# Feature-major operands for layers 0 and 1 made by transposing DMAs of 16-bit planes through DRAM instead of TensorE transposes

A Trainium2 kernel in Tile, reviewed for correctness before it was run.

## The reference

~~~python
import numpy as np
import jax
import jax.numpy as jnp
def _softmax(x, axis=-1):
    return jax.nn.softmax(x, axis=axis)
def _gelu(x):
    return jax.nn.gelu(x, approximate=True)
def _silu(x):
    return jax.nn.silu(x)
def _sigmoid(x):
    return jax.nn.sigmoid(x)
def _layernorm(x, axis=-1, eps=1e-5):
    m = jnp.mean(x, axis=axis, keepdims=True)
    v = jnp.var(x, axis=axis, keepdims=True)
    return (x - m) / jnp.sqrt(v + eps)
def _scatter_add(tgt, idx, src, axis=0):
    return tgt.at[idx].add(src)
def _segment_sum(src, seg, n):
    return jax.ops.segment_sum(src, seg, n)
kernel_name = 'mk_adj_preln_d4_adj_64_1405c8'
def setup_inputs(seed: int = 0):
    np.random.seed(seed)
    _w = jnp.asarray
    def _rec_inputs():
        import jax
        import jax.numpy as jnp
        _gk = jax.random.key(seed)
        x = -0.0002928 + 1 * jax.random.normal(jax.random.fold_in(_gk, 1), (8, 2048, 64), jnp.float32)
        _a = jax.random.bernoulli(jax.random.fold_in(_gk, 2), 0.00390625, (2048, 2048))
        _a = jnp.logical_or(_a, jnp.swapaxes(_a, -1, -2))
        _a = jnp.logical_or(_a, jnp.eye(2048, dtype=bool))
        _af = _a.astype(jnp.float32)
        _af = _af / jnp.maximum(_af.sum(-1, keepdims=True), 1.0)
        adj = _af
        return x, adj
    x, adj = _rec_inputs()
    def _L0_gnn_setup():
        import jax, jax.numpy as jnp
        import numpy as np
        key = jax.random.key(seed)
        ks = jax.random.split(key, 5)
        B, N, IN, OUT, K, D = (32, 2048, 64, 64, 3, 16)
        x = jax.random.normal(ks[0], (B, N, IN), dtype=jnp.float32)
        A = jax.random.uniform(ks[1], (N, N), dtype=jnp.float32)
        A = A / jnp.sum(A, axis=-1, keepdims=True)
        embedding = jax.random.normal(ks[2], (N, D), dtype=jnp.float32) * 0.3
        weight = jax.random.normal(ks[3], (D, K, IN, OUT), dtype=jnp.float32) * 0.1
        bias = jax.random.normal(ks[4], (D, OUT), dtype=jnp.float32) * 0.1
        return {'x': x, 'A': A, 'embedding': embedding, 'weight': weight, 'bias': bias}
    _L0_gnn_all = _L0_gnn_setup()
    _L0_gnn_in = {k: v for k, v in _L0_gnn_all.items() if k in ('embedding', 'weight', 'bias', )}
    del _L0_gnn_all
    def _L1_gnn_setup():
        import jax, jax.numpy as jnp
        import numpy as np
        MAX_STEPS = 3
        key = jax.random.key(seed)
        ks = jax.random.split(key, 7)
        B, N, D = (1, 8192, 64)
        return {'causal_vars': jax.random.normal(ks[0], (B, N, D), dtype=jnp.float32), 'adj_matrix': jax.random.uniform(ks[1], (N, N), dtype=jnp.float32), 'intervention_value': jax.random.normal(ks[2], (B, D), dtype=jnp.float32), 'W1': jax.random.normal(ks[3], (D, 2 * D), dtype=jnp.float32) * (1.0 / np.sqrt(2 * D)), 'b1': jax.random.normal(ks[4], (D,), dtype=jnp.float32) * 0.01, 'W2': jax.random.normal(ks[5], (D, D), dtype=jnp.float32) * (1.0 / np.sqrt(D)), 'b2': jax.random.normal(ks[6], (D,), dtype=jnp.float32) * 0.01, 'intervention_idx': 0}
    _L1_gnn_all = _L1_gnn_setup()
    _L1_gnn_in = {k: v for k, v in _L1_gnn_all.items() if k in ('intervention_value', 'W1', 'b1', 'W2', 'b2', )}
    del _L1_gnn_all
    def _L2_gnn_setup():
        import jax, jax.numpy as jnp
        import numpy as np
        B, N, F_DIM, OUT_DIM = (1, 16384, 64, 64)
        INV_SQRT2 = 1.0 / np.sqrt(2.0)
        key = jax.random.key(seed)
        k = jax.random.split(key, 6)
        x = jax.random.normal(k[0], (B, N, F_DIM), dtype=jnp.float32)
        adj = jax.random.uniform(k[1], (N, N), dtype=jnp.float32) * (1.0 / N)
        w_nl = jax.random.normal(k[2], (F_DIM, 2), dtype=jnp.float32) * 0.5
        b_nl = jax.random.normal(k[3], (F_DIM,), dtype=jnp.float32) * 0.1
        w_out = jax.random.normal(k[4], (OUT_DIM, F_DIM), dtype=jnp.float32) * (1.0 / np.sqrt(F_DIM))
        b_out = jax.random.normal(k[5], (OUT_DIM,), dtype=jnp.float32) * 0.1
        return {'x': x, 'adj': adj, 'w_nl': w_nl, 'b_nl': b_nl, 'w_out': w_out, 'b_out': b_out}
    _L2_gnn_all = _L2_gnn_setup()
    _L2_gnn_in = {k: v for k, v in _L2_gnn_all.items() if k in ('w_nl', 'b_nl', 'w_out', 'b_out', )}
    del _L2_gnn_all
    def _L3_gnn_setup():
        import jax, jax.numpy as jnp
        import numpy as np
        B, N, C = (4, 4096, 64)
        ALPHA = 0.2
        THRESHOLD = 0.5
        NEG_INF = -9000000000000000.0
        key = jax.random.key(seed)
        k1, k2, k3 = jax.random.split(key, 3)
        inp = jax.random.normal(k1, (B, N, C), dtype=jnp.float32)
        adj = jax.random.uniform(k2, (N, N), dtype=jnp.float32)
        bound = 1.414 * float(np.sqrt(6.0 / (2 * C + 1)))
        a = jax.random.uniform(k3, (2 * C, 1), dtype=jnp.float32, minval=-bound, maxval=bound)
        return {'input': inp, 'adj': adj, 'a': a}
    _L3_gnn_all = _L3_gnn_setup()
    _L3_gnn_in = {k: v for k, v in _L3_gnn_all.items() if k in ('a', )}
    del _L3_gnn_all
    return {
        "x": x,
        "adj": adj,
        "L0_gnn_embedding": _L0_gnn_in["embedding"],
        "L0_gnn_weight": _L0_gnn_in["weight"],
        "L0_gnn_bias": _L0_gnn_in["bias"],
        "L1_gnn_intervention_value": _L1_gnn_in["intervention_value"],
        "L1_gnn_W1": _L1_gnn_in["W1"],
        "L1_gnn_b1": _L1_gnn_in["b1"],
        "L1_gnn_W2": _L1_gnn_in["W2"],
        "L1_gnn_b2": _L1_gnn_in["b2"],
        "L2_gnn_w_nl": _L2_gnn_in["w_nl"],
        "L2_gnn_b_nl": _L2_gnn_in["b_nl"],
        "L2_gnn_w_out": _L2_gnn_in["w_out"],
        "L2_gnn_b_out": _L2_gnn_in["b_out"],
        "L3_gnn_a": _L3_gnn_in["a"],
    }
def reference(x, adj, L0_gnn_embedding, L0_gnn_weight, L0_gnn_bias, L1_gnn_intervention_value, L1_gnn_W1, L1_gnn_b1, L1_gnn_W2, L1_gnn_b2, L2_gnn_w_nl, L2_gnn_b_nl, L2_gnn_w_out, L2_gnn_b_out, L3_gnn_a):
    import jax
    import jax.numpy as jnp
    def _L0_gnn_ref(x, A, embedding, weight, bias):
        import jax, jax.numpy as jnp
        import numpy as np
        K = weight.shape[1]
        N = A.shape[-2]
        w = jnp.einsum('nd,dkio->nkio', embedding, weight)
        b = jnp.einsum('nd,do->no', embedding, bias)
        As = [jnp.eye(N, dtype=x.dtype)]
        if K > 1:
            As.append(A)
        for _ in range(2, K):
            As.append(2.0 * (A @ As[-1]) - As[-2])
        A_stack = jnp.stack(As, 0)
        x_g = jnp.einsum('knm,bmc->bnkc', A_stack, x)
        out = jnp.einsum('bnki,nkio->bno', x_g, w)
        return out + b
    def _L1_gnn_ref(causal_vars, adj_matrix, intervention_value, W1, b1, W2, b2, intervention_idx):
        import jax, jax.numpy as jnp
        import numpy as np
        MAX_STEPS = 3
        v = causal_vars.at[:, intervention_idx].set(intervention_value)
        for _ in range(MAX_STEPS):
            effects = jnp.einsum('nm,bmd->bnd', adj_matrix, v)
            h = jnp.concatenate([v, effects], axis=-1)
            h = jax.nn.relu(jnp.einsum('bnk,dk->bnd', h, W1) + b1)
            v = jnp.einsum('bnk,dk->bnd', h, W2) + b2
        return v
    def _L2_gnn_ref(x, adj, w_nl, b_nl, w_out, b_out):
        import jax, jax.numpy as jnp
        import numpy as np
        B, N, F_DIM, OUT_DIM = (1, 16384, 64, 64)
        INV_SQRT2 = 1.0 / np.sqrt(2.0)
        agg = jnp.einsum('ij,bjf->bif', adj, x)
        c = jnp.asarray(INV_SQRT2, dtype=agg.dtype)
        wave = jnp.stack([agg * c, agg * c], axis=-1)
        agg_nl = jnp.einsum('bnfk,fk->bnf', wave, w_nl) + b_nl
        out = jnp.einsum('bnf,of->bno', agg_nl, w_out) + b_out
        return out
    def _L3_gnn_ref(input, adj, a):
        import jax, jax.numpy as jnp
        import numpy as np
        B, N, C = (4, 4096, 64)
        ALPHA = 0.2
        THRESHOLD = 0.5
        NEG_INF = -9000000000000000.0
        h = input
        a1 = a[:C, 0]
        a2 = a[C:, 0]
        s1 = h @ a1
        s2 = h @ a2
        e = s1[:, :, None] + s2[:, None, :]
        e = jnp.where(e > 0, e, ALPHA * e)
        mask = adj[None, :, :] > THRESHOLD
        att = jnp.where(mask, e, NEG_INF)
        att = jax.nn.softmax(att, axis=2)
        h_prime = jnp.einsum('bij,bjc->bic', att, h)
        return jax.nn.elu(h_prime)
    h = jnp.maximum(_layernorm(x, axis=-1), 0.0)
    x = x + _L0_gnn_ref(h, adj, L0_gnn_embedding, L0_gnn_weight, L0_gnn_bias)
    h = jnp.maximum(_layernorm(x, axis=-1), 0.0)
    x = x + _L1_gnn_ref(h, adj, L1_gnn_intervention_value, L1_gnn_W1, L1_gnn_b1, L1_gnn_W2, L1_gnn_b2, 0)
    h = jnp.maximum(_layernorm(x, axis=-1), 0.0)
    x = x + _L2_gnn_ref(h, adj, L2_gnn_w_nl, L2_gnn_b_nl, L2_gnn_w_out, L2_gnn_b_out)
    h = jnp.maximum(_layernorm(x, axis=-1), 0.0)
    x = x + _L3_gnn_ref(h, adj, L3_gnn_a)
    return x
~~~

## The kernel before

This version passed the check below.

Parts that the change does not touch are left out, as marked.

~~~python
from contextlib import ExitStack, nullcontext
import concourse.bass as bass
import concourse.tile as tile
from concourse import mybir
from concourse.masks import make_identity
from concourse._compat import with_exitstack
F32 = mybir.dt.float32
F32R = mybir.dt.float32r
BF16 = mybir.dt.bfloat16
I32 = mybir.dt.int32
U8 = mybir.dt.uint8
AF = mybir.ActivationFunctionType
ALU = mybir.AluOpType
AX = mybir.AxisListType
EPS = 1e-5
ALPHA = 0.2
THRESHOLD = 0.5
INV_SQRT2 = 2.0 ** -0.5
KR, QE, CAP = 80.0, 50.0, 26.0
def kernel_body(tc: tile.TileContext, *args):
    nc = tc.nc
    with tc.tile_pool(name="flagp", bufs=1) as flagp:
        flag = flagp.tile([1, 1], I32, name="flag")
        uniform_path(tc, flag, *args)
        other = nc.values_load(flag[0:1, 0:1], min_val=0, max_val=1)
        with tc.If(other > 0):
            general_path(tc, *args)
@with_exitstack
def uniform_path(
# ... lines 30 to 36 left out
    bias: bass.AP,
    iv: bass.AP,
    w1: bass.AP,
    b1: bass.AP,
# ... lines 41 to 48 left out
):
    nc = tc.nc
    P = 128
    B, N, C = x.shape
    NP = B // 2
    NCH = N // P
    NB = N // 512
    D, K = weight.shape[0], weight.shape[1]
    DG = 512 // C
    G2 = 2 * NCH
    dram = ctx.enter_context(tc.tile_pool(name="dram", bufs=1, space=bass.MemoryType.DRAM))
    pro, prx = ExitStack(), ExitStack()
    psums = [pro.enter_context(tc.tile_pool(name="psump", bufs=1, space=bass.MemoryType.PSUM))]
    consts = ctx.enter_context(tc.tile_pool(name="consts", bufs=1))
    adjp = ctx.enter_context(tc.tile_pool(name="adjp", bufs=1))
    small = ctx.enter_context(tc.tile_pool(name="small", bufs=2))
    work = ctx.enter_context(tc.tile_pool(name="work", bufs=2))
    BT = adjp.tile([P, NCH, N], F32R, name="BT")
    xs = [dram.tile([P, NCH, 2 * C], F32, name=f"xs{p}") for p in range(NP)]
    hs = [dram.tile([P, NCH, 2 * C], F32, name=f"hs{p}") for p in range(NP)]
    crowD = dram.tile([1, N], F32, name="crowD")
    biasD = dram.tile([P, NCH, C], F32, name="biasD")
    t1D = dram.tile([P, N], F32, name="t1D")
    MD = dram.tile([N, N], BF16, name="MD")
    def bank(tag, name):
        return psums[-1].tile([P, 512], F32, tag=tag, name=name)
    def keep_warm(tag, times):
        warm = bank(tag, "warm")
        for _ in range(times):
            nc.tensor.matmul(warm[:, :P], ones, ones, start=True, stop=True)
    def block(tag, name, bufs):
        return work.tile([P, 4, 2 * C], F32, tag=tag, name=name, bufs=bufs)
    ident = consts.tile([P, P], F32, name="ident")
    nc.gpsimd.memset(ident, 0.0)
    order = [nc.gpsimd.affine_select(
        out=ident, in_=ident, compare_op=ALU.not_equal, fill=1.0, base=0,
        pattern=[[-1, P]], channel_multiplier=1,
    )]
    ones = consts.tile([P, P], F32, name="ones")
    nc.vector.memset(ones, 1.0)
    mhalf = consts.tile([P, 8], F32, name="mhalf")
    nc.gpsimd.memset(mhalf, -0.5)
    def part(nb):
        return slice(4 * nb, 4 * nb + 4)
    def rows_of(a, m):
# ... lines 94 to 98 left out
    def nodes(acc):
        return acc.rearrange("p j f -> p (j f)").rearrange("p (e j c) -> p j e c", e=2, c=C)
    def load_x(layer, p, nb, queue=nc.sync):
        acc = block("acc", f"acc_{layer}_{p}_{nb}", 2)
        fill_x(acc, layer, p, nb, queue)
        return acc
    def fill_x(acc, layer, p, nb, queue=nc.sync):
        if layer == 0:
            return queue.dma_start(runs(acc), runs_of(x, p, nb))
        return queue.dma_start(acc, xs[p][:, part(nb), :])
    def load_h(p, nb, name, pool):
        t = pool.tile([P, 4, 2 * C], F32, tag="hb", name=f"hb_{name}", bufs=2 if lastp else 3)
        (nc.sync if lastp else nc.scalar).dma_start(t, hs[p][:, part(nb), :])
        return t
    def load_crow(nb, name, tag="crow"):
        t = work.tile([P, 512], F32, tag=tag, name=f"crow_{name}", bufs=2)
        nc.sync.dma_start(t, crowD[:, nb * 512:(nb + 1) * 512].to_broadcast([P, 512]))
        return t
    def groups(t):
        return t.rearrange("p j (b c) -> p (j b) c", b=2)
    def split(t):
# ... lines 120 to 126 left out
    def norm_stages(xt, name, done, out_):
        z = block("z", f"z_{name}", 3)
        g = groups(z)
        mean = small.tile([P, 8], F32, name="mean")
        nc.vector.tensor_reduce(each(mean), nodes(xt), axis=AX.X, op=ALU.add)
        for e in range(2):
            firsts.append(nc.vector.scalar_tensor_tensor(
                split(z)[:, :, e], each(mean)[:, :, e, None].to_broadcast([P, 4, C]), -1.0 / C,
                nodes(xt)[:, :, e], op0=ALU.mult, op1=ALU.add
            ))
        sq = block("sq", f"sq_{name}", 1)
        squares.append(nc.scalar.activation(sq, z, AF.Square))
        yield
        var = small.tile([P, 8], F32, name="var", bufs=3)
        nc.vector.tensor_reduce(var, groups(sq), axis=AX.X, op=ALU.add)
        variances.append(
            nc.vector.tensor_scalar(var, var, 1.0 / C, EPS, op0=ALU.mult, op1=ALU.add)
        )
        rstd = small.tile([P, 8], F32, name="rstd", bufs=3)
        powers.append(nc.gpsimd.tensor_tensor(rstd, var, mhalf, op=ALU.pow))
        yield
        h = z if out_ is None else out_
        scales.append(nc.vector.scalar_tensor_tensor(
            groups(h), g, 0.0, rstd[:, :, None].to_broadcast([P, 8, C]), op0=ALU.max, op1=ALU.mult
        ))
        done(h)
        yield
    def norm_relu(xt, name, done, out_=None):
        n = norm_stages(xt, name, done, out_)
        next(n)
        pending.append([n, 2])
    def go_on():
        with tc.issue_after(ahead.pop().ins) if ahead else nullcontext():
            for e in list(pending):
                next(e[0])
# ... lines 162 to 170 left out
    copies = []
    lastp = []
    def halves(src, name, pool=None, later=None):
        pool, bufs = (work, 6) if pool is None else (pool, 4)
        Hq = pool.tile([P, 4, 2 * C], F32R, tag="H", name=f"H_{name}", bufs=bufs)
        Lq = pool.tile([P, 4, 2 * C], F32R, tag="L", name=f"L_{name}", bufs=bufs)
        Hv, Lv = (split(a) if len(src.shape) == 4 else a for a in (Hq, Lq))
        copies.append(nc.scalar.copy(Hv, src))
        def rest():
            lows.append(nc.vector.tensor_tensor(Lv, src, Hv.bitcast(F32), op=ALU.subtract))
        rest() if later is None else later.append(rest)
        return Hq, Lq
    def scaled(ps, out, crow):
# ... lines 184 to 188 left out
        return out
    def product(hl, nb, name, out, crow, fill={}, tag="mm"):
        ps = bank(tag, f"bv_{name}")
        chunks(ps, hl, nb, range(NCH), fill)
        return scaled(ps, out, crow)
    def chunks(ps, hl, nb, ms, fill={}):
        for m in ms:
            for i in range(2):
                nc.tensor.matmul(
                    ps, hl[m // 4][i][:, m % 4, :], BT[:, m, nb * 512:(nb + 1) * 512],
                    start=(m == 0 and i == 0), stop=(m == NCH - 1 and i == 1),
                )
            if m in fill:
                fill[m]()
    def transposed(src, name):
        pt = psums[-1].tile([P, 4, P], F32, tag="tr", name=f"pt_{name}")
        for t in range(4):
            nc.tensor.transpose(pt[:, t, :], src(t), ident)
        return pt
    def to_feat(h, out, name):
        pt = transposed(lambda t: h[:, t, :], name)
        nc.scalar.copy(out, pt.rearrange("p t n -> p (t n)"))
        return out
    l0 = ExitStack()
    l0t = ctx.enter_context(tc.tile_pool(name="l0t", bufs=1))
    l0f = []
    def term(k, name):
        pool = l0t if k == 1 else l0f[0]
        return pool.tile([P, 512], F32, tag=f"t{k}", name=name, bufs=(2, 4, 1)[k])
    def norm_0(p, nb, also=None, xt=None):
        def done(z):
            if also is not None:
                also(z)
            stored.append(
                (nc.gpsimd if xt is None else nc.scalar).dma_start(hs[p][:, part(nb), :], z)
            )
        if xt is not None:
            return norm_stages(xt, f"0_{p}_{nb}", done, None)
        norm_relu(load_x(0, p, nb), f"0_{p}_{nb}", done)
    l0p = l0.enter_context(tc.tile_pool(name="l0p", bufs=1))
    wt = l0p.tile([P, K, D * C], F32, name="wt")
    prox = prx.enter_context(tc.tile_pool(name="prox", bufs=1))
    emb = consts.tile([P, NCH, D], F32, name="emb")
    norm_order = tuple((p, nb) for nb in range(NB) for p in range(2))
    x01, loads = [], []
    def load_x01(queue):
        p, nb = norm_order[len(x01)]
        nm = f"x_{p}_{nb}"
        if p == 1:
            t = term(1, nm).rearrange("p (j f) -> p j f", j=4)
        else:
            t = block("acc" if nb < 2 else "crow", nm, 2)
        loads.append(fill_x(t, 0, p, nb, queue))
        x01.append(t)
    def spare(tag, name):
        return work.tile([P, 512], F32, tag=tag, name=name, bufs=6)
    BTf = BT.bitcast(F32)
    cols = consts.tile([P, NCH, 1], F32, name="cols")
# ... lines 247 to 264 left out
    def pool_loads(behind, what):
        order.append(behind)
        for f, i in what:
            with tc.issue_after(order[-1].ins):
                f(i)
            order.append(loads[-1])
    def behind_a(f, made):
        with tc.issue_after(chain_a[-1].ins) if chain_a else nullcontext():
            f()
        chain_a.append(made[-1])
    def sign(m):
        def half(hf):
            part_ = slice(hf * (N // 2), (hf + 1) * (N // 2))
            signs.append(nc.scalar.activation(BT[:, m, part_], BTf[:, m, part_], AF.Sign))
        for hf in range(2):
            behind_a(lambda: half(hf), signs)
    crows = []
    def make_crow(nb):
        pg = transposed(lambda t: cols[:, 4 * nb + t, :].to_broadcast([P, P]), f"c_{nb}")
        tag = "crow" if nb < 2 else "acc"
        crow = work.tile([P, 512], F32, tag=tag, name=f"crow_{nb}", bufs=2)
# ... lines 286 to 294 left out
    mask = prox.tile([P, 8, 1], F32, name="mask")
    bias8 = prox.tile([P, 1, C], F32, name="bias8")
# ... lines 297 to 305 left out
    def make_mask():
        nc.gpsimd.memset(mask, 1.0)
        for base, step, sign_ in ((0, -D, 1), (D - 1, D, -1)):
            last = nc.gpsimd.affine_select(
                out=mask[:, :, 0], in_=mask[:, :, 0], compare_op=ALU.is_ge, fill=0.0,
                base=base, pattern=[[step, 8]], channel_multiplier=sign_,
            )
        return last
    def turn_emb(last):
        pe = bank("tr", "pe")
        with tc.issue_after(last.ins):
            for g in range(2):
                nc.tensor.transpose(
# ... lines 319 to 322 left out
    def bias_products(last):
        for g in range(2):
            pb = bank("tr", f"pb_{g}")
            with tc.issue_after(last.ins):
                nc.tensor.matmul(pb, eT[:, g * P:(g + 1) * P], bd, start=True, stop=True)
            chain_v.append(nc.vector.tensor_copy(bnb[g], pb))
            nc.gpsimd.dma_start(
                biasD[:, 8 * g:8 * g + 8, :], bnb[g].rearrange("p (j c) -> p j c", c=C)
            )
    def back(src, p, nb):
        pt = transposed(lambda t: src[:, t * P:(t + 1) * P], f"t1_{p}_{nb}")
        return halves(pt, f"t1_{p}_{nb}")
    def term1(p, hl, behind):
        t1T, hl1 = [], []
        def go_back(nb):
# ... lines 338 to 422 left out
    for m in range(NCH):
# ... lines 424 to 428 left out
        if m % 2 and m < 12:
# ... lines 430 to 432 left out
            if k == 6:
                with tc.issue_after(order[-1].ins):
                    order.append(nc.gpsimd.tensor_tensor(
                        bd.rearrange("p (j c) -> p j c", c=C), bias8.to_broadcast([P, 8, C]),
                        mask.to_broadcast([P, 8, C]), op=ALU.mult,
                    ))
        if m == 13:
# ... lines 440 to 445 left out
        if m > 0:
            with tc.issue_after(last.ins):
                last = step(1, m - 1, banks[1])
        if m > 13:
            with tc.issue_after(last.ins):
                for nb in (0, 1) if m == 14 else (2, 3):
                    make_crow(nb)
    with tc.issue_after(last.ins):
        step(1, NCH - 1, banks[1])
    for k in range(K):
        wt_load = nc.sync.dma_start(wt[C:, k, :], wt[:C, k, :])
    t1T, hl1 = [], []
    for nb in range(NB):
        t1T.append(scaled(banks[0][nb], term(1, f"t1T_0_0_{nb}"), crows[nb]))
    def to_t1D(ps, nb):
        tx = work.tile([P, 512], F32, tag="z", name=f"t1T_0_1_{nb}a", bufs=3)
# ... lines 462 to 466 left out
    for nb in range(3):
        to_t1D(banks[1][nb], nb)
    h_first = spare("H", "h_first").rearrange("p (j f) -> p j f", j=4)
    nc.sync.dma_start(h_first, hs[0][:, part(0), :])
    nm = "0_1_3a"
    tx = work.tile([P, 512], F32, tag="z", name=f"t1T_{nm}", bufs=3)
    ps = bank("b1", f"bv_{nm}")
    for m in range(NCH):
        if m in (2, 7, 12):
            go_back(1 + m // 5)
        for i in range(2):
            nc.tensor.matmul(
                ps, hls[1][m // 4][i][:, m % 4, :], BT[:, m, 3 * 512:],
                start=(m == 0 and i == 0), stop=(m == NCH - 1 and i == 1),
            )
    scaled(ps, tx, crows[3])
    nc.gpsimd.dma_start(t1D[:, 3 * 512:], tx)
    with tc.issue_after(lows[-1].ins):
        nc.vector.tensor_tensor(wt[:, 0, :], wt[:, 0, :], wt[:, 2, :], op=ALU.subtract)
        nc.vector.tensor_scalar(wt[:, 2, :], wt[:, 2, :], 2.0, None, op0=ALU.mult)
    ahead.clear()
    prx.close()
    l0f.append(l0.enter_context(tc.tile_pool(name="l0f", bufs=1)))
    l0q = l0.enter_context(tc.tile_pool(name="l0q", bufs=1))
    wD = dram.tile([P, 8, P], F32, name="wD")
    def fill_row(t, src):
        nc.sync.dma_start(
            t.rearrange("p (b c) -> p b c", b=2),
            bass.AP(tensor=src.tensor, offset=src.offset, ap=[[0, P], [0, 2], [1, C]]),
        )
    def col(src, width, name, t=None):
        t = consts.tile([P, width], F32, name=name) if t is None else t
        for hf in range(2):
            with tc.issue_after(wt_load.ins):
                nc.sync.dma_start(t[hf * C:(hf + 1) * C, :], src)
        return t
    b2r = l0q.tile([P, C], F32, name="b2r")
    with tc.issue_after(wt_load.ins):
        nc.sync.dma_start(b2r, b2[None, :].to_broadcast([P, C]))
    b1c = consts.tile([P, 1], F32, name="b1c")
    b1s = consts.tile([P, 1], F32, name="b1s")
    def make_weights():
        col(b1[:, None], 1, "b1c", b1c)
        b2c = col(b2[:, None], 1, "b2c")
        bnl = col(b_nl[:, None], 1, "bnl")
        wn = col(w_nl, 2, "wnl")
        ws = consts.tile([P, 1], F32, name="wsum")
        raw = block("z", "wz0", 3)
        nc.gpsimd.memset(raw, 0.0)
        for i, w in enumerate((w1[:, :C], w1[:, C:], w2, w_out)):
            for hf in range(2):
                hs_ = slice(hf * C, (hf + 1) * C)
                nc.sync.dma_start(raw[hs_, i, hs_], w)
        yield
        tr, pr = (block("z", f"wz{i}", 3) for i in (1, 2))
        nc.vector.tensor_copy(tr, transposed(lambda t: raw[:, t, :], "wT"))
        nc.vector.tensor_copy(w1e, tr[:, 1])
        ps = psums[-1].tile([P, 4, P], F32, tag="tr", name="wP")
        b2b, bnb = b2c.to_broadcast([P, P]), bnl.to_broadcast([P, P])
        pairs = ((raw[:, 2], tr[:, 0]), (raw[:, 2], tr[:, 1]), (b2b, tr[:, 1]), (bnb, tr[:, 3]))
        for i, (lhsT, rhs) in enumerate(pairs):
            nc.tensor.matmul(ps[:, i, :], lhsT, rhs, start=True, stop=True)
        nc.vector.tensor_copy(pr, ps)
        p1 = bank("tr", "wb1s")
        nc.tensor.matmul(p1[:, :1], tr[:, 0], b2c, start=True, stop=True)
        nc.vector.tensor_tensor(b1s, p1[:, :1], b1c, op=ALU.add)
        fill_row(raw[:, 0, :], b_out)
        nc.vector.tensor_tensor(pr[:, 3, :], pr[:, 3, :], raw[:, 0, :], op=ALU.add)
        with tc.issue_after(chain[-1].ins):
            nc.vector.tensor_scalar(wn, wn, INV_SQRT2, None, op0=ALU.mult)
            nc.vector.tensor_tensor(ws, wn[:, 0:1], wn[:, 1:2], op=ALU.add)
        nc.vector.tensor_scalar(tr[:, 3, :], tr[:, 3, :], ws, None, op0=ALU.mult)
        for hf in range(2):
            with tc.issue_after(wt_load.ins):
                nc.sync.dma_start(ivt[:, hf * C:(hf + 1) * C], iv)
        nc.gpsimd.dma_start(wD[:, 0:4], tr)
        nc.gpsimd.dma_start(wD[:, 4:8], pr)
        yield
    w1e = consts.tile([P, P], F32, name="w1e")
    ivt = consts.tile([1, P], F32, name="ivt")
    def feat(i, name):
        if i == 0:
            return term(1, name)
        return lastp[0].tile([P, 512], F32, tag="fm", name=name, bufs=4)
    two = (slice(0, C), slice(C, P))
    def back_two(fTs, wmat, name):
        ps = psums[-1].tile([P, 2, 512], F32, tag="big", name=f"bn_{name}")
        for i, fT in enumerate(fTs):
            for t in range(4):
                for hf in range(2):
                    for bb in range(2):
                        at = t * P + hf * C
                        nc.tensor.matmul(
                            ps[two[hf], bb, (4 * i + t) * C:(4 * i + t + 1) * C],
                            fT[two[bb], at:at + C], wmat[two[bb], two[bb]],
                            start=True, stop=True,
                        )
        return ps.rearrange("p b (t c) -> p t b c", c=C)
    def back_whole(fT, wmat, name):
        ps = bank("mm", f"bn_{name}").rearrange("p (t f) -> p t f", t=4)
        for t in range(4):
            nc.tensor.matmul(ps[:, t, :], fT[:, t * P:(t + 1) * P], wmat, start=True, stop=True)
        return ps
    items = [(1, p) for p in range(NP)] + [(2, p) for p in range(NP)]
    ops = {}
    relus = []
    def begin_next(n, q):
        if n >= len(items):
            return
        layer, p = items[n]
        nm = f"{layer}_{p}_{q}"
        hl, gT = ops.setdefault(n, ([], []))
        h = load_h(p, q, nm, lastp[0] if n else l0q)
        if layer == 2:
            hl.append(halves(h, nm))
            return
        if q == 0:
            with tc.issue_after(relus[-1].ins) if relus else nullcontext():
                nc.scalar.copy(h[0:1, 0, :], ivt)
        gT.append(to_feat(h, feat(0, f"gT_{nm}"), nm))
    def first_operand(q):
        begin_next(0, q)
        hl, gT = ops[0]
        hl.append(halves(back_whole(gT[q], w1e, f"u_{q}"), f"u_{q}"))
    def halve_two(n, q):
        if n < NP:
            hl, gT = ops[n]
            ps = back_two(gT[q:q + 2], w1e, f"u_{n}_{q}")
            for i in range(2):
                hl.append(halves(ps[:, 4 * i:4 * i + 4], f"u_{n}_{q + i}"))
    def rows4(r, times=4):
        return r.rearrange("p (b c) -> p b c", b=2)[:, None].to_broadcast([P, times, 2, C])
    def keep(p, nb, acc, name, more):
        norm_relu(acc, name, lambda z: nc.gpsimd.dma_start(hs[p][:, part(nb), :], z))
        nc.gpsimd.tensor_tensor(nodes(acc), nodes(acc), more, op=ALU.add)
        kept.append(nc.gpsimd.dma_start(xs[p][:, part(nb), :], acc))
    chain, kept = [], []
    def node_weights(p, nb, terms, between):
        acc = load_x(0, p, nb)
        bn = l0q.tile([P, 4, C], F32, name="bn", bufs=2)
        nc.sync.dma_start(bn, biasD[:, part(nb), :])
        odd = l0q.tile([P, 4, 2 * C], F32, name="odd")
        av, ov = nodes(acc), nodes(odd)
        for t in range(4):
            ts = slice(t * P, (t + 1) * P)
            for dg in range(D // DG):
                y = psums[-1].tile([P, 2, 512], F32, tag="big", name=f"y_{p}_{nb}_{t}_{dg}")
# ... lines 614 to 620 left out
                for d in range(DG):
                    e = dg * DG + d
                    yd, ec = y[:, :, d * C:(d + 1) * C], emb[:, 4 * nb + t, e:e + 1]
                    xj = (av, ov)[d % 2][:, t]
                    old = xj if e != 1 else bn[:, t, None, :].to_broadcast([P, 2, C])
                    last = nc.vector.scalar_tensor_tensor(
                        xj, yd, ec, old, op0=ALU.mult, op1=ALU.add
                    )
            ahead.append(last)
            chain.append(last)
            go_on()
            between(nb, t)
        nc.vector.tensor_tensor(acc, acc, odd, op=ALU.add)
        keep(p, nb, acc, f"1_{p}_{nb}", b2r[:, None, None].to_broadcast([P, 4, 2, C]))
    def feat_0(p, q):
        h = h_first if p + q == 0 else load_h(p, q, f"f0_{p}_{q}", l0q)
        return to_feat(h, term(0, f"t0T_{p}_{q}"), f"0_{p}_{q}")
    first_t0 = []
    for p in range(NP):
        hl_next, t1T_next = [], []
        loaded = {}
        def load_next(q):
            nm = f"0_{p + 1}_{q}"
            if p == 0:
                loaded[q] = l0q.tile([P, 512], F32, tag="hb", name=f"t1b_{nm}", bufs=3)
                nc.scalar.dma_start(loaded[q], t1D[:, q * 512:(q + 1) * 512])
            elif p + 1 < NP:
                loaded[q] = load_h(p + 1, q, nm, l0q)
        def halve_next(q):
            if q in loaded:
                src = loaded.pop(q)
                with tc.issue_after(chain[-1].ins):
                    hl_next.append(
                        back(src, 1, q) if p == 0 else halves(src, f"0_{p + 1}_{q}")
                    )
        def between(nb, t):
            if 4 * p + nb + 1 == 4 * NP:
                first_operand(t)
            elif nb == 2 and t == 1:
                halve_next(0)
            elif nb == 3:
                halve_next(t + 1)
                if t == 0:
                    load_next(3)
        def reload_t1(q):
            t = term(1, f"t1T_0_1_{q}")
            nc.sync.dma_start(t, t1D[:, q * 512:(q + 1) * 512])
            t1T_next.append(t)
        if p > 1:
            steps = make_weights()
            def behind(nb):
                if p + 1 < NP:
                    norm_0(p + 1, nb)
                elif nb in (0, 2):
                    next(steps)
            t1T, hl1 = term1(p, hl, behind)
        for nb in range(NB):
            nm = f"0_{p}_{nb}b"
            crow = load_crow(nb, nm)
            t2T = product(
                hl1, nb, nm, term(2, f"t2T_{nm}"), crow,
                fill={12: lambda: first_t0.append(feat_0(0, 0))} if p + nb == 0 else {},
                tag="mm" if p + nb else "b6",
            )
            if p + nb == 0:
                t0T = first_t0[0]
            go_on()
            t0T_next = feat_0(*divmod(4 * p + nb + 1, 4)) if 4 * p + nb + 1 < 4 * NP else None
            if p + nb == 0:
                pro.close()
                psums.append(ctx.enter_context(
                    tc.tile_pool(name="psum", bufs=2, space=bass.MemoryType.PSUM)
                ))
            if nb == 3:
                load_next(2)
            node_weights(p, nb, (t0T, t1T[nb], t2T), between)
            t0T = t0T_next
            if nb in (1, 2):
                load_next(nb - 1)
            with tc.issue_after(kept[-1].ins):
                m = 4 * p + nb
                nc.gpsimd.dma_start(rows_of(MD, m), BTf[:, m, :])
            if p == 0:
# ... lines 704 to 707 left out
        else:
            hl = hl_next
    l0.close()
    lastw = ctx.enter_context(tc.tile_pool(name="lastw", bufs=1))
    wl = lastw.tile([P, 8, P], F32, name="wl")
    nc.sync.dma_start(wl, wD)
    w1vT, w1eT, w2T, wos, w1v2, w1e2, r1e, rbo = (wl[:, i, :] for i in range(8))
    lastp.append(ctx.enter_context(tc.tile_pool(name="lastp", bufs=1)))
    bad = lastp[0].tile([P, NCH, NB], F32, name="bad")
    tested = []
    def test_load():
        if len(tested) == NCH * NB:
            return
        i, q = divmod(len(tested), NB)
        rows, part_ = slice(i * P, (i + 1) * P), slice(q * 512, (q + 1) * 512)
        st = lastp[0].tile([P, 512], F32, name="st", bufs=3)
        nc.sync.dma_start(st, adj[rows, part_])
        mt = lastp[0].tile([P, 512], BF16, name="mt", bufs=3)
        nc.sync.dma_start(mt, MD[part_, rows], transpose=True)
        tested.append((st, mt))
    def test(k):
        i, q = divmod(k, NB)
        st, mt = tested[k]
        junk = lastp[0].tile([P, 512], U8, name="junk")
# ... lines 732 to 736 left out
    def test_end():
        for op, lim in ((ALU.is_gt, THRESHOLD), (ALU.is_lt, 0.0)):
            w = lastp[0].tile([P, NCH, 1], F32, name="w", bufs=2)
            nc.vector.tensor_scalar(w, cols, lim, None, op0=op)
            nc.vector.tensor_tensor(bad[:, :, 0:1], bad[:, :, 0:1], w, op=ALU.add)
        tot = lastp[0].tile([P, 1], F32, name="tot")
        nc.vector.tensor_reduce(tot, bad.rearrange("p i q -> p (i q)"), axis=AX.X, op=ALU.add)
        pf = bank("tr", "pf")
        nc.tensor.matmul(pf[:1, :1], tot, ones[:, :1], start=True, stop=True)
        nc.vector.tensor_scalar(flag, pf[:1, :1], 0.0, None, op0=ALU.is_gt)
    carry = []
    def step1(n, p, st, hl, gT):
        last = st == 2
        nm = f"1_{p}_{st}"
        g_new, hl_new, crow_of = [], [], {}
        def map_two(nb):
            ph = [bank("tr", f"ph_{nm}_{nb}_{bb}") for bb in range(2)]
            w = w1v2 if st else w1vT
            for i in range(2):
                for bb in range(2):
                    nc.tensor.matmul(
                        ph[bb][two[bb ^ i], :], w[two[bb], two[bb]], gT[nb + i][two[bb], :],
                        start=True, stop=True,
                    )
            for i in range(2):
                for bb in range(2):
                    nc.scalar.copy(gT[nb + i][two[bb], :], ph[bb][two[bb ^ i], :])
        def finish_two(nb):
            ps = back_two(g_new[nb:nb + 2], w2T if last else w1e2, f"{nm}_{nb}")
            if not last:
                nc.vector.tensor_tensor(ps, ps, rows4(r1e, 8), op=ALU.add)
            for i in range(2):
                pn = ps[:, 4 * i:4 * i + 4]
                if last:
                    acc = load_x(1, p, nb + i)
                    nc.vector.tensor_tensor(nodes(acc), pn, nodes(acc), op=ALU.add)
                    keep_it = lambda i=i, acc=acc: keep(
                        p, nb + i, acc, f"2_{p}_{nb + i}", rows4(rbo)
                    )
                    later.append(keep_it) if i else keep_it()
                else:
                    hl_new.append(halves(pn, f"{nm}_{nb + i}"))
        def sums_of(nb):
            crow_of[nb] = load_crow(nb, f"{nm}_{nb}")
            return bank("mm", f"bv_{nm}_{nb}")
        def scale(ps, nb):
            g_new.append(scaled(ps, feat((st + 1) % 2, f"g_{nm}_{nb}"), crow_of[nb]))
        def add(nb):
            g = g_new[nb]
            gadd = nc.vector.tensor_tensor(g, g, gT[nb], op=ALU.add)
            relus.append(nc.scalar.activation(g, g, AF.Relu, bias=b1s if st else b1c))
            if not last:
                k = 2 * (8 * p + 4 * st + nb)
                with tc.issue_after(gadd.ins):
                    test(k)
                    test(k + 1)
        halves_of = range(NCH // 2), range(NCH // 2, NCH)
        ps0 = sums_of(0)
        other = n > 0 and st == 0
        chunks(ps0, hl, 0, halves_of[0], {4: lambda: begin_next(n, 3)} if other else {})
        if carry:
            carry.pop()()
# ... lines 799 to 838 left out
    sel = lastp[0].tile([P, P], F32, name="sel")
# ... lines 840 to 856 left out
    def sums(g):
# ... lines 858 to 867 left out
        if nb == NB - 1 or g + 2 == NP * NB:
            if not final:
                four = lastp[0].tile([P, 2 * C], F32, name="four")
# ... lines 871 to 899 left out
    def layer2(n, p):
# ... lines 901 to 912 left out
        for nb in range(NB):
# ... lines 914 to 931 left out
            e = lastp[0].tile([P, 512], F32, tag="st", name=f"e_{nm}", bufs=3)
# ... lines 933 to 966 left out
):
    nc = tc.nc
    P = 128
    B, N, C = x.shape
    NP = B // 2
    NCH = N // P
    NB = N // 512
    D, K = weight.shape[0], weight.shape[1]
    DG = 512 // C
    G2 = 2 * NCH
    consts = ctx.enter_context(tc.tile_pool(name="g_consts", bufs=1))
    adjp = ctx.enter_context(tc.tile_pool(name="g_adjp", bufs=1))
    work = ctx.enter_context(tc.tile_pool(name="g_work", bufs=2))
    small = ctx.enter_context(tc.tile_pool(name="g_small", bufs=2))
    dram = ctx.enter_context(tc.tile_pool(name="g_dram", bufs=1, space=bass.MemoryType.DRAM))
    psum = ctx.enter_context(tc.tile_pool(name="g_psum", bufs=2, space=bass.MemoryType.PSUM))
    adjT = adjp.tile([P, NB, NCH, 512], F32, name="adjT")
    xs = [dram.tile([P, NCH, 2 * C], F32, name=f"g_xs{p}") for p in range(NP)]
    def node_tile(name):
        return work.tile([P, NCH, 2 * C], F32, tag="nm", name=name)
    def feat_tile(name):
        return work.tile([P, N], F32, tag="fm", name=name)
    def blk(tag, name, parts=P):
        return work.tile([parts, 512], F32, tag=tag, name=name)
    def bank(tag, name):
        return psum.tile([P, 512], F32, tag=tag, name=name)
    ident = consts.tile([P, P], F32, name="ident")
    make_identity(nc, ident)
    mhalf = consts.tile([P, G2], F32, name="mhalf")
    nc.vector.memset(mhalf, -0.5)
    qe_col = consts.tile([P, 1], F32, name="qe_col")
    nc.vector.memset(qe_col, QE)
    def load_x(layer, p):
        xt = work.tile([P, NCH, 2 * C], F32, tag="x", name=f"x_{layer}_{p}")
# ... lines 1001 to 1007 left out
        return xt
    def store_x(layer, p, xt):
        if layer < 3:
            nc.gpsimd.dma_start(xs[p], xt)
# ... lines 1012 to 1020 left out
    def norm_relu(xt, name, pad=0):
        if pad:
            h = work.tile([P, NCH, 2, C + pad], F32, tag="nm", name=f"h_{name}")
# ... lines 1024 to 1027 left out
        mean = small.tile([P, G2], F32, name="mean")
# ... lines 1029 to 1031 left out
        var = small.tile([P, G2], F32, name="var")
# ... lines 1033 to 1039 left out
        rstd = small.tile([P, G2], F32, name="rstd")
# ... lines 1041 to 1045 left out
    def adj_mm(v, nb, name):
# ... lines 1047 to 1049 left out
        return ps
    def to_feat(v, name):
        vT = feat_tile(f"T_{name}")
        for nb in range(NB):
# ... lines 1054 to 1060 left out
    l0p = l0.enter_context(tc.tile_pool(name="g_l0p", bufs=1))
    emb = l0p.tile([P, NCH, D], F32, name="emb")
    nc.sync.dma_start(emb, embedding.rearrange("(j p) d -> p j d", p=P))
    bias_t = l0p.tile([D, C], F32, name="bias_t")
# ... lines 1065 to 1081 left out
    wt = l0p.tile([P, K, D * C], F32, name="wt")
# ... lines 1083 to 1090 left out
    bias_n = l0p.tile([P, NCH, C], F32, name="bias_n")
# ... lines 1092 to 1105 left out
    def two_halves(src, width, name, pool=None):
        t = (pool or consts).tile([P, width], F32, name=name)
# ... lines 1108 to 1110 left out
    def row(src, reps, name, pool=None):
        t = (pool or consts).tile([P, reps, C], F32, name=name)
        nc.sync.dma_start(t, bass.AP(tensor=src.tensor, offset=src.offset, ap=[[0, P], [0, reps], [1, C]]))
        return t
    def block_diag_T(src, name, pool=None):
# ... lines 1116 to 1120 left out
        t = (pool or consts).tile([P, P], F32, name=name)
# ... lines 1122 to 1127 left out
    def load_later():
# ... lines 1129 to 1136 left out
        for name in ("w1v", "w1e"):
            ps = bank("tr", f"ps_{name}2")
            nc.tensor.matmul(ps[:, :P], w2n, later[name], start=True, stop=True)
            t = consts.tile([P, P], F32, name=f"{name}2")
# ... lines 1141 to 1146 left out
        later["r1e"] = consts.tile([P, P], F32, name="r1e")
# ... lines 1148 to 1151 left out
        later["b1s"] = consts.tile([P, 1], F32, name="b1s")
        nc.vector.tensor_tensor(later["b1s"], ps[:, :1], later["b1"], op=ALU.add)
        later["b2r"] = row(b2, 2, "b2r")
        ivt = consts.tile([1, 2 * C], F32, name="ivt")
# ... lines 1156 to 1158 left out
    def load_last(pool):
# ... lines 1160 to 1165 left out
        ws = pool.tile([P, 1], F32, name="wsum")
# ... lines 1167 to 1169 left out
    def layer0(p, xt, h, hook):
# ... lines 1171 to 1193 left out
        for nb in range(NB):
# ... lines 1195 to 1199 left out
            for t in range(4):
# ... lines 1201 to 1203 left out
                for dg in range(D // DG):
                    y = psum.tile([P, 2, 512], F32, tag="big", name=f"y_{p}_{j}_{dg}")
# ... lines 1206 to 1219 left out
    def back_to_nodes(fT, wmat, name):
        ps = psum.tile([P, 4, 2 * C], F32, tag="big", name=f"bn_{name}")
# ... lines 1222 to 1284 left out
    def scores(p, h, l3p, ones):
        hg = h.rearrange("p j b c -> p (j b) c")[:, :, :C]
        s1 = l3p.tile([P, NCH, 2], F32, name="s1", bufs=1)
        s2 = l3p.tile([P, NCH, 2], F32, name="s2", bufs=1)
# ... lines 1289 to 1297 left out
        mx = l3p.tile([P, 2], F32, name="mx", bufs=1)
# ... lines 1299 to 1301 left out
        mx2 = l3p.tile([2, 1], F32, name="mx2", bufs=1)
# ... lines 1303 to 1305 left out
        S = l3p.tile([P, 2], F32, name="S", bufs=1)
# ... lines 1307 to 1310 left out
        G = l3p.tile([P, NCH, 2], F32, name="G")
        R = l3p.tile([P, NCH, 2], F32, name="R")
        E = l3p.tile([P, NCH, 2], F32, name="E")
# ... lines 1314 to 1321 left out
        hsum = l3p.tile([P, 2 * C], F32, name="hsum")
# ... lines 1323 to 1327 left out
    def attention(p, xt, h, l3p, G, R, hsum, hook):
        nc.gpsimd.tensor_scalar(xt, xt, -1.0, None, op0=ALU.add)
        for bb in range(2):
            bs = slice(bb * C, (bb + 1) * C)
            for n2 in range(NB // 2):
                Grow = l3p.tile([P, 2, 512], F32, name="Grow")
# ... lines 1334 to 1341 left out
                acc = psum.tile([P, 2, 512], F32, tag="big", name=f"acc_{p}_{bb}_{n2}")
# ... lines 1343 to 1362 left out
    def finish_into(l3p):
        def finish(xt, acc, hsum, bs, nb, nm):
            oT = blk("blka", f"oT_{nm}", C + 1)
            nc.scalar.copy(oT, acc)
            po = psum.tile([P, 4, P], F32, tag="mm", name=f"po_{nm}")
# ... lines 1368 to 1371 left out
            o = l3p.tile([P, 4, C + 1], F32, name="o")
            nc.scalar.copy(o, po[:, :, :C + 1])
            none = l3p.tile([P, 4, 1], F32, name="none")
            rden = l3p.tile([P, 4, 1], F32, name="rden")
# ... lines 1376 to 1397 left out
    for n in range(4 * NP):
        layer, p = n // NP, n % NP
        if layer == 1 and p == 0:
            l0.close()
            load_last(ctx.enter_context(tc.tile_pool(name="g_lastp", bufs=1)))
        if layer == 3 and p == 0:
            l3p = l3.enter_context(tc.tile_pool(name="g_l3p", bufs=2))
            ones = l3p.tile([P, P], F32, name="ones", bufs=1)
# ... lines 1406 to 1428 left out
_INS = [
# ... lines 1430 to 1433 left out
_OUTS = [((8, 2048, 64), "float32")]
def kernel(**inputs):
# ... lines 1436 to 1442 left out
    for name in _INS:
        a = _np.ascontiguousarray(inputs[name])
        arrays[f"in_{name}_dram"] = a
        args.append(nc.dram_tensor(f"in_{name}_dram", a.shape, _mybir.dt.from_np(a.dtype), kind="ExternalInput").ap())
    for i, (shape, dtype) in enumerate(_OUTS):
        dt = _mybir.dt.from_np(_np.dtype(dtype))
        args.append(nc.dram_tensor(f"out_{i}_dram", shape, dt, kind="ExternalOutput").ap())
# ... lines 1450 to 1455 left out
~~~

## The change

The kernel needs the normalized activations with features on partitions. This version splits each fp32 block into a low and a high 16-bit plane and writes the planes to a DRAM scratch. It then reads each plane back with a transposing DMA and interleaves the two planes into an fp32 tile on ScalarE. That takes the fp32 transposes off TensorE and PSUM, and the intervention value becomes a per-feature column written to node 0 after the join.

~~~diff
--- before.py
+++ after.py
@@ -8,8 +8,9 @@
 F32R = mybir.dt.float32r
 BF16 = mybir.dt.bfloat16
 I32 = mybir.dt.int32
 U8 = mybir.dt.uint8
+U16 = mybir.dt.uint16
 AF = mybir.ActivationFunctionType
 ALU = mybir.AluOpType
 AX = mybir.AxisListType
 EPS = 1e-5
@@ -69,8 +70,11 @@
     crowD = dram.tile([1, N], F32, name="crowD")
     biasD = dram.tile([P, NCH, C], F32, name="biasD")
     t1D = dram.tile([P, N], F32, name="t1D")
     MD = dram.tile([N, N], BF16, name="MD")
+    hp = [[
+        dram.tile([NB, 2, P, 512], U16, name=f"hp{layer}_{p}") for p in range(NP)
+    ] for layer in range(2)]
     def bank(tag, name):
         return psums[-1].tile([P, 512], F32, tag=tag, name=name)
     def keep_warm(tag, times):
         warm = bank(tag, "warm")
@@ -109,8 +113,32 @@
     def load_h(p, nb, name, pool):
         t = pool.tile([P, 4, 2 * C], F32, tag="hb", name=f"hb_{name}", bufs=2 if lastp else 3)
         (nc.sync if lastp else nc.scalar).dma_start(t, hs[p][:, part(nb), :])
         return t
+    def bits(t):
+        return t.bitcast(U16)
+    def store_planes(h, layer, p, nb):
+        pl = bits(block("sq", f"pl_{layer}_{p}_{nb}", 1).rearrange("p t f -> p (t f)"))
+        hv = bits(h.rearrange("p t f -> p (t f)")).rearrange("p (q s) -> p s q", s=2)
+        pl = pl.rearrange("p (s q) -> p s q", s=2)
+        for s in range(2):
+            nc.scalar.copy(pl[:, s], hv[:, s])
+        nc.gpsimd.dma_start(hp[layer][p][nb].rearrange("s p q -> p s q"), pl)
+    def load_planes(layer, p, nb, pool):
+        t = pool.tile([P, 512], F32, tag="hb", name=f"pt_{layer}_{p}_{nb}", bufs=2 if lastp else 3)
+        pt = bits(t).rearrange("f (s n) -> f s n", s=2)
+        for s in range(2):
+            nc.sync.dma_start(
+                pt[:, s].bitcast(BF16),
+                hp[layer][p][nb, s].rearrange("p (t f) -> (p t) f", t=4).bitcast(BF16),
+                transpose=True,
+            )
+        return pt
+    def join_planes(pt, out):
+        ov = bits(out).rearrange("f (t n s) -> f s t n", t=4, s=2)
+        for s in range(2):
+            nc.scalar.copy(ov[:, s], pt[:, s].rearrange("f (n t) -> f t n", t=4))
+        return out
     def load_crow(nb, name, tag="crow"):
         t = work.tile([P, 512], F32, tag=tag, name=f"crow_{name}", bufs=2)
         nc.sync.dma_start(t, crowD[:, nb * 512:(nb + 1) * 512].to_broadcast([P, 512]))
         return t
@@ -221,8 +249,10 @@
                 also(z)
             stored.append(
                 (nc.gpsimd if xt is None else nc.scalar).dma_start(hs[p][:, part(nb), :], z)
             )
+            if xt is None:
+                store_planes(z, 0, p, nb)
         if xt is not None:
             return norm_stages(xt, f"0_{p}_{nb}", done, None)
         norm_relu(load_x(0, p, nb), f"0_{p}_{nb}", done)
     l0p = l0.enter_context(tc.tile_pool(name="l0p", bufs=1))
@@ -535,16 +565,14 @@
         with tc.issue_after(chain[-1].ins):
             nc.vector.tensor_scalar(wn, wn, INV_SQRT2, None, op0=ALU.mult)
             nc.vector.tensor_tensor(ws, wn[:, 0:1], wn[:, 1:2], op=ALU.add)
         nc.vector.tensor_scalar(tr[:, 3, :], tr[:, 3, :], ws, None, op0=ALU.mult)
-        for hf in range(2):
-            with tc.issue_after(wt_load.ins):
-                nc.sync.dma_start(ivt[:, hf * C:(hf + 1) * C], iv)
+        col(iv.rearrange("o c -> c o"), 1, "ivt", ivt)
         nc.gpsimd.dma_start(wD[:, 0:4], tr)
         nc.gpsimd.dma_start(wD[:, 4:8], pr)
         yield
     w1e = consts.tile([P, P], F32, name="w1e")
-    ivt = consts.tile([1, P], F32, name="ivt")
+    ivt = consts.tile([P, 1], F32, name="ivt")
     def feat(i, name):
         if i == 0:
             return term(1, name)
         return lastp[0].tile([P, 512], F32, tag="fm", name=name, bufs=4)
@@ -575,16 +603,16 @@
             return
         layer, p = items[n]
         nm = f"{layer}_{p}_{q}"
         hl, gT = ops.setdefault(n, ([], []))
-        h = load_h(p, q, nm, lastp[0] if n else l0q)
         if layer == 2:
-            hl.append(halves(h, nm))
+            hl.append(halves(load_h(p, q, nm, lastp[0]), nm))
             return
+        pt = load_planes(1, p, q, lastp[0] if n else l0q)
+        with tc.issue_after(relus[-1].ins) if relus else nullcontext():
+            gT.append(join_planes(pt, feat(0, f"gT_{nm}")))
         if q == 0:
-            with tc.issue_after(relus[-1].ins) if relus else nullcontext():
-                nc.scalar.copy(h[0:1, 0, :], ivt)
-        gT.append(to_feat(h, feat(0, f"gT_{nm}"), nm))
+            nc.scalar.copy(gT[0][:, 0:1], ivt)
     def first_operand(q):
         begin_next(0, q)
         hl, gT = ops[0]
         hl.append(halves(back_whole(gT[q], w1e, f"u_{q}"), f"u_{q}"))
@@ -595,10 +623,12 @@
             for i in range(2):
                 hl.append(halves(ps[:, 4 * i:4 * i + 4], f"u_{n}_{q + i}"))
     def rows4(r, times=4):
         return r.rearrange("p (b c) -> p b c", b=2)[:, None].to_broadcast([P, times, 2, C])
-    def keep(p, nb, acc, name, more):
-        norm_relu(acc, name, lambda z: nc.gpsimd.dma_start(hs[p][:, part(nb), :], z))
+    def store_h(z, p, nb):
+        nc.gpsimd.dma_start(hs[p][:, part(nb), :], z)
+    def keep(p, nb, acc, name, more, store=store_h):
+        norm_relu(acc, name, lambda z: store(z, p, nb))
         nc.gpsimd.tensor_tensor(nodes(acc), nodes(acc), more, op=ALU.add)
         kept.append(nc.gpsimd.dma_start(xs[p][:, part(nb), :], acc))
     chain, kept = [], []
     def node_weights(p, nb, terms, between):
@@ -630,13 +660,19 @@
             chain.append(last)
             go_on()
             between(nb, t)
         nc.vector.tensor_tensor(acc, acc, odd, op=ALU.add)
-        keep(p, nb, acc, f"1_{p}_{nb}", b2r[:, None, None].to_broadcast([P, 4, 2, C]))
-    def feat_0(p, q):
-        h = h_first if p + q == 0 else load_h(p, q, f"f0_{p}_{q}", l0q)
-        return to_feat(h, term(0, f"t0T_{p}_{q}"), f"0_{p}_{q}")
-    first_t0 = []
+        keep(p, nb, acc, f"1_{p}_{nb}", b2r[:, None, None].to_broadcast([P, 4, 2, C]),
+             lambda z, p, nb: store_planes(z, 1, p, nb))
+    first_t0, restaged = [], []
+    def restage(times):
+        for _ in range(times):
+            p, q = divmod(len(restaged) + 1, NB)
+            if p > 1:
+                return
+            h = block("z", f"h_{p}_{q}", 3)
+            restaged.append(nc.sync.dma_start(h, hs[p][:, part(q), :]))
+            store_planes(h, 0, p, q)
     for p in range(NP):
         hl_next, t1T_next = [], []
         loaded = {}
         def load_next(q):
@@ -653,8 +689,10 @@
                     hl_next.append(
                         back(src, 1, q) if p == 0 else halves(src, f"0_{p + 1}_{q}")
                     )
         def between(nb, t):
+            if t == 2 and ahead_t0:
+                join_planes(*ahead_t0)
             if 4 * p + nb + 1 == 4 * NP:
                 first_operand(t)
             elif nb == 2 and t == 1:
                 halve_next(0)
@@ -678,24 +716,31 @@
             nm = f"0_{p}_{nb}b"
             crow = load_crow(nb, nm)
             t2T = product(
                 hl1, nb, nm, term(2, f"t2T_{nm}"), crow,
-                fill={12: lambda: first_t0.append(feat_0(0, 0))} if p + nb == 0 else {},
+                fill={12: lambda: first_t0.append(
+                    to_feat(h_first, term(0, "t0T_0_0"), "0_0_0")
+                )} if p + nb == 0 else {},
                 tag="mm" if p + nb else "b6",
             )
             if p + nb == 0:
                 t0T = first_t0[0]
             go_on()
-            t0T_next = feat_0(*divmod(4 * p + nb + 1, 4)) if 4 * p + nb + 1 < 4 * NP else None
+            ahead_t0 = []
             if p + nb == 0:
                 pro.close()
                 psums.append(ctx.enter_context(
                     tc.tile_pool(name="psum", bufs=2, space=bass.MemoryType.PSUM)
                 ))
+            if p == 0:
+                restage(2)
             if nb == 3:
                 load_next(2)
+            if 4 * p + nb + 1 < 4 * NP:
+                at = divmod(4 * p + nb + 1, NB)
+                ahead_t0 = [load_planes(0, *at, l0q), term(0, "t0T_%d_%d" % at)]
             node_weights(p, nb, (t0T, t1T[nb], t2T), between)
-            t0T = t0T_next
+            t0T = ahead_t0[-1] if ahead_t0 else None
             if nb in (1, 2):
                 load_next(nb - 1)
             with tc.issue_after(kept[-1].ins):
                 m = 4 * p + nb
~~~

## The check

The check is the build for the chip, then a run in the instruction-level simulator with its race detector on. The run must end, and the outputs must be finite and agree with the reference within bounds. The ways it can end:

A. it passes
B. a data race: two accesses to the same memory (SBUF, PSUM or DRAM) that nothing orders, a PSUM bank conflict among them
C. a semaphore race: a wait that different increments can meet, or an increment or clear that is not ordered with a wait and can change what the wait sees
D. deadlock or hang: instructions wait on each other for ever, whether the build finds the cycle, the simulator stops, or the run times out
E. NaN or inf turns up in an output or on the way
F. wrong values: finite, but they differ from the reference by more than the check allows
G. a read of memory that was never written or still holds another tile's data, or an access out of bounds
H. the build refuses the kernel: no space, an operand or instruction that the hardware rules do not allow, or a check of the builder such as low-precision accumulation
I. the chip stops the program with an error

## The review, before the run

**Layout.** `store_planes` sends word `q` of a row to `pl[:, s, q]`, with `q = t*128 + f`. `load_planes` reads each plane as `"p (t f) -> (p t) f"`, a contiguous [512, 128] block. Its transpose is `pt[f, s, 4*n + t]`. `join_planes` reads `"f (n t) -> f t n"` and writes `"f (t n s) -> f s t n"`, so `out[f, t*128+n] = h[n, t, f]`. This is what `to_feat` gave. Split and join use the same `s` order.

**Numerics.** Every uint16 is exact in fp32, so ScalarE copies between U16 views lose nothing. Both values of `s` are written in `pl`, `pt` and `out`, so no bytes stay unwritten.

**Coverage of `hp`.** Pairs 2 and 3 are stored by `norm_0` when `xt is None`. `restage(2)` in four trips covers the seven blocks (0,1) to (1,3), and its eighth call returns at `p > 1`. The loads of pair 0 blocks 1, 2, 3 and of (1,0) each follow their store in the same trip or an earlier one. Layer 1 planes come from `keep` in `node_weights` and are first read in the last trip of `p = 3`. The `keep` in `node_weights` no longer overwrites `hs`, and each restaging load is traced before the `keep` of its block, so restaging reads layer 0 data. Stores on gpsimd and loads on sync touch one DRAM tile, so Tile orders them.

**Slots of `sq`, one buffer.** With two norms pending in `p = 0`, the code order is sq_A, sq_B, pl_1, pl_2, pl_A, pl_B. The slot passes to pl_1 once the variance reduce of B has run, and that reduce needs no plane copy. Where stage 3 of an older norm precedes stage 2 of a newer one, the reduce is on VectorE and can go ahead of the waiting ScalarE copy.

**Slots of `z`, three buffers.** z_A, z_B and the first restaged block fill all three. The second restaged block takes the first one's slot after its two copies. The free pool permits that; a fixed rotation would have closed a cycle through pl_A.

**Slots of `hb`, three in `l0q`.** The worst trip is `nb == 3`: two prefetches plus the plane tile. The last prefetch is traced after `halve_next(1)` frees the first. In `lastp` there are two; a plane tile is now held until its join, and a join waits only on earlier relus and a `t1` slot, as the old copy into `gT` did for its slot.

**Terms.** `t0` has two buffers and the join at `t == 2` writes the second while the first is read. `ahead_t0` is set before every `node_weights`. On the final trip it is empty and `first_operand` runs instead.

**Intervention.** Node 0 is column 0. `ivt` is [P, 1] with both halves filled by `col`, and `nc.scalar.copy(gT[0][:, 0:1], ivt)` follows the join on the same tile and engine. `iv.rearrange("o c -> c o")` ends in a dimension of size 1, like `b1[:, None]`.

**Transpose rules.** The destination is SBUF, the type is 2-byte, there are 128 partitions and the second plane starts 1024 bytes in. The Trainium skill's DMA page ("DMA: Bandwidth & Descriptors") warns that transposes on two streams corrupt each other. Here both `MD` and `hp` transposes are issued from `nc.sync`, so there is one stream. Their shape equals that of the existing `MD` transpose.

**Least trust.** `pt[:, s].bitcast(BF16)` gives the low plane a float type. Low halves of nonzero fp32 values are close to random, so about 1 in 256 looks like a bf16 inf or NaN. The DMA should only move bits. Even a canonicalized NaN would shift a value by at most 64 units of 2^23, far below any bound. Only a finiteness check on DMA data would object, and nothing visible shows one. Next come the size-changing `bitcast(U16)` and U16 operands on ScalarE, which the builder must accept.

PSUM use only falls, and SBUF gains no new tag.

Chances: A 0.63, B 0.02, C 0.01, D 0.07, E 0.11, F 0.04, G 0.03, H 0.08, I 0.01.
Forecast: A

## The result

The version produced NaN or inf.

~~~text
NonfiniteError: hp0_0_89 has 108 nan elements, 0.164794921875%
~~~

## The repair

A later version passed the same check. Against the failing version:

~~~diff
--- before.py
+++ after.py
@@ -122,20 +122,20 @@
         pl = pl.rearrange("p (s q) -> p s q", s=2)
         for s in range(2):
             nc.scalar.copy(pl[:, s], hv[:, s])
         nc.gpsimd.dma_start(hp[layer][p][nb].rearrange("s p q -> p s q"), pl)
     def load_planes(layer, p, nb, pool):
         t = pool.tile([P, 512], F32, tag="hb", name=f"pt_{layer}_{p}_{nb}", bufs=2 if lastp else 3)
         pt = bits(t).rearrange("f (s n) -> f s n", s=2)
         for s in range(2):
             nc.sync.dma_start(
-                pt[:, s].bitcast(BF16),
-                hp[layer][p][nb, s].rearrange("p (t f) -> (p t) f", t=4).bitcast(BF16),
+                pt[:, s],
+                hp[layer][p][nb, s].rearrange("p (t f) -> (p t) f", t=4),
                 transpose=True,
             )
         return pt
     def join_planes(pt, out):
         ov = bits(out).rearrange("f (t n s) -> f s t n", t=4, s=2)
         for s in range(2):
             nc.scalar.copy(ov[:, s], pt[:, s].rearrange("f (n t) -> f t n", t=4))
         return out
     def load_crow(nb, name, tag="crow"):
~~~

## Why

**The cause.** `store_planes` cuts each fp32 word of the normalized block into two 16-bit halves. `pl[:, 0]` holds the low halves and `pl[:, 1]` the high halves, both as U16, and they go to `hp[layer][p][nb]`. `load_planes` then reads each plane through `hp[layer][p][nb, s].rearrange("p (t f) -> (p t) f", t=4).bitcast(BF16)` into `pt[:, s].bitcast(BF16)`. In that transfer, mantissa bits carry a floating-point type; `join_planes` reads the result as U16 again.

A high half is safe. It is the sign, the exponent and the top of the mantissa of a finite fp32 number, so read as bf16 it is finite too. A low half is the bottom 16 mantissa bits. Read as bf16, its top bit becomes a sign, the next eight an exponent and the last seven a mantissa. It is NaN when the eight are all ones and the seven are not all zero, which is 2 × 127 = 254 of 65536 patterns.

**The message.** One plane read by one transposing DMA is [512, 128], which is 65536 elements. 108 / 65536 is exactly 0.164794921875 %, so the count was taken over one whole plane. The name `hp0_0_89` begins as `name=f"hp{layer}_{p}"` does for layer 0, pair 0.

The count also fits the arithmetic. The block has passed a ReLU, so about half its words are zero. If the low halves of the rest are near uniform, about 32768 × 254 / 65536 = 127 NaN patterns are expected in a low plane. 108 is near that. A high plane should have none.

**Order of events.** In trip `p == 0`, `nb == 0`, `restage(2)` stores the planes of blocks (0,1) and (0,2). Then `load_planes(0, *at, l0q)` with `at = (0, 1)` traces the first transposing reads of `hp[0][0]`. Blocks (0,2) and (0,3) are read in the same way in the next two trips. The stores raise no such question, because both sides of them are U16.

**Another reading, closed.** Unwritten memory is also filled with NaN. The message gives no positions, but 0.16 % of a plane does not look like a missing write, and the repair adds no write and no ordering.

**The repair.** It drops the two `.bitcast(BF16)` calls, on destination and source. The `transpose=True` DMA then moves U16, which has no NaN. The repair shows only this hunk, and the version with it passes. So the plane layout, the restaging, the joins, the slots and the intervention column are not at fault.

The same 2-byte elements go to the same places as before. The repair therefore corrects a wrong element type rather than a wrong computation. For the values it mainly takes the false NaNs out of the checker's sight, and it does so honestly: the data were never bf16.

**Not settled.** The message does not say which block or plane was read, nor what the suffix `_89` counts. No run shows whether the failing version would have given right outputs had the check let it go on.

## On a chip

Probably harmless on a chip, but this is not run: source and destination have the same 2-byte type, so no cast is asked for, and the Trainium skill's page "DMA: Bandwidth & Descriptors" describes the transpose as the X-bar reordering data on the write side. No page states what it does with NaN bit patterns. That page's dtype row names bf16 and fp16 for the ucode-transpose path, so the U16 form is shown only by the build and the simulator.

## The review in hindsight

The review named the cause under "Least trust" but chose A. It wrote that the low plane has a float type and that "about 1 in 256 looks like a bf16 inf or NaN", then dismissed it: "Only a finiteness check on DMA data would object, and nothing visible shows one."

That step assumed the absence of a check from silence. Outcome E was printed as NaN or inf "in an output or on the way", so values in between were in scope.

Nor was the rate turned into a count. `hp[layer][p][nb, s]` is 65536 elements, and with half of them zero after the ReLU that gives about 127 NaN patterns per low plane. With a check on the way, failure is then nearly certain rather than the 0.11 given to E.

The side remark on a canonicalized NaN is also wrong. Setting the quiet bit moves the low word by 64 at most, but replacing the word by one fixed NaN can also flip its top bit, which is worth 32768. The unit should be 2^-23 of the binade.

The layout, `hp` coverage, slot and intervention findings agree with the repaired version, which kept all of that code.

## What to carry to other kernels

When raw bits are moved in 16-bit pieces, check that every access, DMAs included, has an integer type and that the instruction's dtype rules allow that type. For wider pieces, check also that no engine copy computes in fp32, which need not keep integers above 2^24 exactly. A float view of the low half of fp32 data can hold NaN patterns even though every number is finite. Work out how many elements of one transfer would read as NaN: 254 of 65536 patterns is small as a rate but comes to about 127 in a plane of 65536 elements of which half are zero. Bits that no arithmetic uses as that float type can still stop a simulated run when a transfer reads them under it.
